# Selective-scan mixer, mixture-of-experts, differential attention and routed attention in fp32

A Trainium2 kernel in Tile, and a series of changes to it. Each change is traced through the code, then its result is given.

The kernel takes four batches through four phases, keeping each batch resident in SBUF as `xs[b]` and adding to it in place. TensorE writes projections, attention products and transposes to PSUM; VectorE and ScalarE read them out, normalise, gate and exponentiate; DMAs issued from sync and scalar load the weights, and sync stores the result. Every SBUF or PSUM pool gives each tag a fixed number of slots: a tile takes a slot at its first write and frees it after its last accessor. Semaphores are generated from the tracked reads and writes, so an instruction waits for its data and for the slot it writes. Softmaxes subtract the row maximum, and the gating of the last phase normalises its masked exponentials by their sum.

## The kernel

This version passes the check below.

~~~python
import math
from contextlib import ExitStack
import concourse.bass as bass
import concourse.tile as tile
from concourse import mybir
from concourse._compat import with_exitstack
from concourse.masks import make_causal_mask, make_identity
F32 = mybir.dt.float32
AF = mybir.ActivationFunctionType
ALU = mybir.AluOpType
AX = mybir.AxisListType
PSUM = bass.MemoryType.PSUM
DRAM = bass.MemoryType.DRAM
P = 128
B, T, C = 4, 1024, 128
NB = T // P
HALF = 512
LN_EPS = 1e-5
NS, DTR, DE = 16, 8, 256
NPROJ = DTR + 2 * NS
E, FF = 8, 512
NK = FF // P
H, HD = 8, 32
LAMBDA_INIT = 0.8 - 0.6 * math.exp(-0.3 * 1)
RMS_EPS = 1e-8
V_CW, V_CB, V_BDT, V_D, V_A = 0, 3, 4, 5, 6
NV = V_A + NS
def bc(ap, shape):
    return ap.unsqueeze(len(shape) - 1).to_broadcast(shape)
@with_exitstack
def model_kernel(ctx: ExitStack, tc: tile.TileContext, a: dict, out: bass.AP):
    nc = tc.nc
    const = ctx.enter_context(tc.tile_pool(name="const", bufs=1))
    small = ctx.enter_context(tc.tile_pool(name="small", bufs=3))
    x_d = a["x"].rearrange("b (n p) c -> b p n c", p=P)
    out_d = out.rearrange("b (n p) c -> b p n c", p=P)
    xs = [const.tile([P, NB, C], F32, name=f"x{b}") for b in range(B)]
    nc.sync.dma_start(xs[0], x_d[0])
    wa = tc.alloc_tile_pool(name="wa", bufs=1, side="right")
    def load(pool, name, shape, src, eng):
        t = pool.tile(shape, F32, name=name)
        eng.dma_start(t, src)
        return t
    vec = load(wa, "vec", [P, 2, NV], a["vec"].rearrange("(h p) v -> p h v", p=P), nc.scalar)
    w_in = load(wa, "w_in", [P, 2 * DE], a["w_in"], nc.scalar)
    w_x = load(wa, "w_x", [P, 2, NPROJ], a["w_x"].rearrange("(h p) r -> p h r", p=P), nc.scalar)
    w_dt = load(wa, "w_dt", [DTR, DE], a["w_dt"], nc.scalar)
    w_o = load(wa, "w_o", [P, 2, C], a["w_o"].rearrange("(h p) c -> p h c", p=P), nc.scalar)
    for b in range(1, B):
        nc.sync.dma_start(xs[b], x_d[b])
    gate_w = load(wa, "gate_w", [P, E], a["gate_w"], nc.sync)
    b1 = load(wa, "b1", [P, (E + 1) * NK], a["b1"], nc.sync)
    b2 = load(wa, "b2", [E + 1, C], a["b2"], nc.sync)
    w1 = wa.tile([P, E + 1, FF], F32, name="w1")
    w2 = wa.tile([P, E + 1, NK, C], F32, name="w2")
    nc.sync.dma_start(w1[:, 0:E, :], a["w1"].rearrange("e c f -> c e f"))
    nc.sync.dma_start(w1[:, E, :], a["sw1"])
    nc.sync.dma_start(w2[:, 0:E, :, :], a["w2"].rearrange("e (k p) c -> p e k c", p=P))
    nc.sync.dma_start(w2[:, E, :, :], a["sw2"].rearrange("(k p) c -> p k c", p=P))
    ident = const.tile([P, P], F32, name="ident")
    make_identity(nc, ident)
    eps = const.tile([P, 1], F32, name="eps")
    nc.vector.memset(eps, LN_EPS)
    before = const.tile([P, E, E], F32, name="before")
    nc.vector.memset(before, 0.0)
    for e in range(1, E):
        nc.vector.memset(before[:, e, 0:e], 1.0)
    sel = const.tile([E + 1, E, P], F32, name="sel")
    nc.vector.tensor_copy(sel, bc(ident[0 : E + 1, 0:E], [E + 1, E, P]))
    def ln_stats(src, n):
        st = small.tile([P, NB, 6], F32, name="ln_st")
        mv = small.tile([P, NB, 2], F32, name="ln_mv")
        for i in range(n):
            nc.vector.bn_stats(st[:, i, :], src[:, i, :])
            nc.vector.bn_aggr(mv[:, i, :], st[:, i, :])
        sd = small.tile([P, NB], F32, name="ln_sd")
        nc.scalar.activation(sd[:, 0:n], mv[:, 0:n, 1], AF.Sqrt, bias=eps)
        rs = small.tile([P, NB], F32, name="ln_rs")
        nc.vector.reciprocal(rs[:, 0:n], sd[:, 0:n])
        return mv, rs
    def layernorm(dst, src, n):
        mv, rs = ln_stats(src, n)
        for i in range(n):
            nc.vector.tensor_scalar(
                dst[:, i, :], src[:, i, :], mv[:, i, 0:1], rs[:, i : i + 1], ALU.subtract, ALU.mult
            )
    def add_layernorm(dst, src, n, pool):
        y = pool.tile([P, n, C], F32, name="ln_y")
        layernorm(y, src, n)
        nc.vector.tensor_tensor(dst, dst, y, ALU.add)
    def transpose_blocks(dst, src, n, pool, tag):
        for g in range(0, n, 4):
            ps = pool.tile([P, HALF], F32, name="tr_ps", tag=tag)
            m = min(4, n - g)
            for i in range(m):
                nc.tensor.transpose(ps[:, i * P : (i + 1) * P], src[:, g + i, :], ident)
            nc.scalar.copy(dst[:, g * P : (g + m) * P], ps[:, 0 : m * P])
    def top2(dst, v, n, pool):
        shape = [P, n, E, E]
        other = v.unsqueeze(2).to_broadcast(shape)
        own = v.unsqueeze(3).to_broadcast(shape)
        gt = pool.tile(shape, F32, name="t2_gt")
        eq = pool.tile(shape, F32, name="t2_eq")
        nc.vector.tensor_tensor(gt, other, own, ALU.is_gt)
        nc.vector.tensor_tensor(eq, other, own, ALU.is_equal)
        nc.vector.tensor_tensor(eq, eq, before.unsqueeze(1).to_broadcast(shape), ALU.mult)
        nc.vector.tensor_tensor(gt, gt, eq, ALU.add)
        rank = pool.tile([P, n, E], F32, name="t2_rank")
        nc.vector.tensor_reduce(rank, gt, AX.X, ALU.add)
        nc.vector.tensor_single_scalar(dst, rank, 2.0, ALU.is_lt)
    def normalized(dst, w, n, pool):
        s = pool.tile([P, n], F32, name="nm_s")
        nc.vector.tensor_reduce(s, w, AX.X, ALU.add)
        r = pool.tile([P, n], F32, name="nm_r")
        nc.vector.reciprocal(r, s)
        nc.vector.tensor_tensor(dst, w, bc(r, [P, n, E]), ALU.mult)
    with ExitStack() as ph:
        p1 = ph.enter_context(tc.tile_pool(name="m1", bufs=1))
        p2 = ph.enter_context(tc.tile_pool(name="m2", bufs=2))
        ps = ph.enter_context(tc.tile_pool(name="m_ps", bufs=4, space=PSUM))
        ps_y = ph.enter_context(tc.tile_pool(name="m_psy", bufs=1, space=PSUM))
        dr = ph.enter_context(tc.tile_pool(name="m_dram", bufs=2, space=DRAM))
        neg_a = wa.tile([P, 2, NS], F32, name="neg_a")
        nc.scalar.activation(neg_a, vec[:, :, V_A : V_A + NS], AF.Exp)
        nc.vector.tensor_scalar_mul(neg_a, neg_a, -1.0)
        for b in range(B):
            xn = p1.tile([P, NB, C], F32, name="m_xn")
            layernorm(xn, xs[b], NB)
            xnT = p1.tile([P, T], F32, name="m_xnT")
            transpose_blocks(xnT, xn, NB, ps, "mps")
            u = p1.tile([P, 2, T + 2], F32, name="m_u")
            nc.gpsimd.memset(u[:, :, 0:1], 0.0)
            nc.gpsimd.memset(u[:, :, T + 1 : T + 2], 0.0)
            zs = p2.tile([P, 2, T], F32, name="m_zs")
            for j in range(4):
                for h in range(2):
                    cols = slice(h * HALF, (h + 1) * HALF)
                    pp = ps.tile([P, HALF], F32, name="m_pp", tag="mps")
                    nc.tensor.matmul(pp, w_in[:, j * P : (j + 1) * P], xnT[:, cols], start=True, stop=True)
                    if j < 2:
                        nc.vector.tensor_copy(u[:, j, 1 + h * HALF : 1 + (h + 1) * HALF], pp)
                    else:
                        nc.scalar.activation(zs[:, j - 2, cols], pp, AF.Silu)
            uc = p2.tile([P, 2, T], F32, name="m_uc")
            for j in range(2):
                cv = p2.tile([P, T], F32, name="m_cv", tag="m_tmp")
                nc.vector.tensor_scalar_mul(cv, u[:, j, 0:T], vec[:, j, V_CW : V_CW + 1])
                for k in range(1, 3):
                    nc.vector.scalar_tensor_tensor(
                        cv, u[:, j, k : k + T], vec[:, j, V_CW + k : V_CW + k + 1], cv, ALU.mult, ALU.add
                    )
                nc.scalar.activation(uc[:, j, :], cv, AF.Silu, bias=vec[:, j, V_CB : V_CB + 1])
            proj = p1.tile([NPROJ, T], F32, name="m_proj")
            for h in range(2):
                cols = slice(h * HALF, (h + 1) * HALF)
                pp = ps.tile([P, HALF], F32, name="m_pp", tag="mps")
                for j in range(2):
                    nc.tensor.matmul(pp[0:NPROJ, :], w_x[:, j, :], uc[:, j, cols], start=j == 0, stop=j == 1)
                nc.scalar.copy(proj[:, cols], pp[0:NPROJ, :])
            bc_d = dr.tile([NPROJ, T], F32, name="m_bcd")
            nc.sync.dma_start(bc_d, proj)
            delta = p2.tile([P, 2, T], F32, name="m_delta")
            du = p2.tile([P, 2, T], F32, name="m_du")
            for j in range(2):
                ex = p2.tile([P, T], F32, name="m_ex", tag="m_tmp")
                lg = p2.tile([P, T], F32, name="m_lg", tag="m_lg", bufs=1)
                bdt = vec[:, j, V_BDT : V_BDT + 1]
                for h in range(2):
                    cols = slice(h * HALF, (h + 1) * HALF)
                    pp = ps.tile([P, HALF], F32, name="m_pp", tag="mps")
                    nc.tensor.matmul(pp, w_dt[:, j * P : (j + 1) * P], proj[0:DTR, cols], start=True, stop=True)
                    nc.scalar.activation(ex[:, cols], pp, AF.Abs, bias=bdt)
                    nc.vector.tensor_scalar(delta[:, j, cols], pp, bdt, 0.0, ALU.add, ALU.max)
                nc.scalar.activation(ex, ex, AF.Exp, scale=-1.0)
                nc.scalar.activation(lg, ex, AF.Ln, bias=1.0)
                nc.vector.tensor_tensor(delta[:, j, :], delta[:, j, :], lg, ALU.add)
                nc.vector.tensor_scalar(lg, ex, 1.0, -1.0, ALU.add, ALU.add)
                nc.vector.tensor_tensor(ex, ex, lg, ALU.subtract)
                nc.vector.tensor_tensor(delta[:, j, :], delta[:, j, :], ex, ALU.add)
                nc.vector.tensor_tensor(du[:, j, :], delta[:, j, :], uc[:, j, :], ALU.mult)
            y_ps = [ps_y.tile([P, T], F32, name=f"m_y{j}") for j in range(2)]
            for n in range(NS):
                bt = p2.tile([P, T], F32, name="m_bt")
                nc.sync.dma_start(bt, bc_d[DTR + n, :].partition_broadcast(P))
                ct = p2.tile([P, T], F32, name="m_ct")
                nc.sync.dma_start(ct, bc_d[DTR + NS + n, :].partition_broadcast(P))
                for j in range(2):
                    da = p2.tile([P, T], F32, name="m_da")
                    nc.scalar.activation(da, delta[:, j, :], AF.Exp, scale=neg_a[:, j, n : n + 1])
                    hb = p2.tile([P, T], F32, name="m_hb")
                    nc.vector.tensor_tensor(hb, du[:, j, :], bt, ALU.mult)
                    hh = p2.tile([P, T], F32, name="m_hh")
                    nc.vector.tensor_tensor_scan(hh, da, hb, 0.0, ALU.mult, ALU.add)
                    nc.vector.tensor_tensor(hb, hh, ct, ALU.mult)
                    for h in range(2):
                        cols = slice(h * HALF, (h + 1) * HALF)
                        nc.tensor.matmul(y_ps[j][:, cols], ident, hb[:, cols], start=n == 0, stop=n == NS - 1)
            y = uc
            for j in range(2):
                nc.vector.scalar_tensor_tensor(
                    y[:, j, :], uc[:, j, :], vec[:, j, V_D : V_D + 1], y_ps[j], ALU.mult, ALU.add
                )
                nc.vector.tensor_tensor(y[:, j, :], y[:, j, :], zs[:, j, :], ALU.mult)
            for g in range(2):
                po = ps.tile([P, 4, C], F32, name="m_po", tag="mps")
                for i in range(4):
                    t0 = (g * 4 + i) * P
                    for j in range(2):
                        nc.tensor.matmul(po[:, i, :], y[:, j, t0 : t0 + P], w_o[:, j, :], start=j == 0, stop=j == 1)
                add_layernorm(xs[b][:, g * 4 : g * 4 + 4, :], po, 4, small)
    wb = ctx.enter_context(tc.tile_pool(name="wb", bufs=1, reuse_waits="tile"))
    w_q = load(wb, "w_q", [P, 2 * H * HD], a["w_q"], nc.sync)
    w_kv = load(wb, "w_kv", [P, 4 * H * HD], a["w_kv"], nc.sync)
    w_out = load(wb, "w_out", [P, 4, C], a["w_out"].rearrange("(k p) c -> p k c", p=P), nc.sync)
    lams = load(wb, "lams", [P, 4, HD], a["lams"].partition_broadcast(P).rearrange("p (k d) -> p k d", k=4), nc.sync)
    gam = load(wb, "gam", [P, 1], a["gam"].unsqueeze(1), nc.sync)
    lnw = load(wb, "lnw", [P, 4, C], a["lnw"].partition_broadcast(P).rearrange("p (k d) -> p k d", k=4), nc.sync)
    sims = load(wb, "sims", [P, 2 * E], a["sims"], nc.sync)
    gates = load(wb, "gates", [P, 2 * E], a["gates"].partition_broadcast(P), nc.sync)
    ew = {}
    for nm in ("q_proj", "k_proj", "v_proj", "o_proj", "e_w1", "e_w2"):
        ew[nm] = load(wb, nm, [P, E, P], a[nm].rearrange("e c h -> c e h"), nc.sync)
    def expert_bcast(combT, e, cols, pool, tag):
        k = combT.shape[0]
        bp = pool.tile([P, HALF], F32, name="eb_ps", tag=tag)
        nc.tensor.matmul(bp, sel[0:k, e, :], combT[:, cols], start=True, stop=True)
        return bp
    def comb_transpose(dst, src, k, pool, tag):
        for g in range(2):
            tp = pool.tile([P, HALF], F32, name="ct_ps", tag=tag)
            for i in range(4):
                nc.tensor.transpose(tp[0:k, i * P : (i + 1) * P], src[:, g * 4 + i, :], ident)
            nc.scalar.copy(dst[:, g * HALF : (g + 1) * HALF], tp[0:k, :])
    with ExitStack() as ph:
        p1 = ph.enter_context(tc.tile_pool(name="f1", bufs=1))
        p2 = ph.enter_context(tc.tile_pool(name="f2", bufs=2))
        p3 = ph.enter_context(tc.tile_pool(name="f3", bufs=3))
        ps_h = ph.enter_context(tc.tile_pool(name="f_psh", bufs=3, space=PSUM))
        ps_b = ph.enter_context(tc.tile_pool(name="f_psb", bufs=2, space=PSUM))
        ps_y = ph.enter_context(tc.tile_pool(name="f_psy", bufs=2, space=PSUM))
        ps_t = ph.enter_context(tc.tile_pool(name="f_pst", bufs=1, space=PSUM))
        for b in range(B):
            xn = p2.tile([P, NB, C], F32, name="f_xn")
            layernorm(xn, xs[b], NB)
            xnT = p2.tile([P, T], F32, name="f_xnT")
            transpose_blocks(xnT, xn, NB, ps_t, "fpt")
            lg = ps_t.tile([P, NB, E], F32, name="f_lg", tag="fpt")
            for i in range(NB):
                nc.tensor.matmul(lg[:, i, :], xnT[:, i * P : (i + 1) * P], gate_w, start=True, stop=True)
            mx = p1.tile([P, NB], F32, name="f_mx")
            nc.vector.tensor_reduce(mx, lg, AX.X, ALU.max)
            pr = p1.tile([P, NB, E], F32, name="f_pr")
            nc.vector.tensor_tensor(pr, lg, bc(mx, [P, NB, E]), ALU.subtract)
            nc.scalar.activation(pr, pr, AF.Exp)
            s2 = p1.tile([P, NB, E], F32, name="f_s2")
            top2(s2, pr, NB, p1)
            nc.vector.tensor_tensor(pr, pr, s2, ALU.mult)
            comb = p1.tile([P, NB, E + 1], F32, name="f_comb")
            nc.vector.memset(comb[:, :, E : E + 1], 1.0)
            normalized(comb[:, :, 0:E], pr, NB, p1)
            combT = p2.tile([E + 1, T], F32, name="f_combT")
            comb_transpose(combT, comb, E + 1, ps_t, "fpt")
            for h in range(2):
                cols = slice(h * HALF, (h + 1) * HALF)
                yp = ps_y.tile([P, HALF], F32, name="f_yp")
                nc.tensor.matmul(yp, b2, combT[:, cols], start=True, stop=False)
                def up(e):
                    ht = p3.tile([P, NK, HALF], F32, name="f_ht")
                    for k in range(NK):
                        hp = ps_h.tile([P, HALF], F32, name="f_hp")
                        nc.tensor.matmul(hp, w1[:, e, k * P : (k + 1) * P], xnT[:, cols], start=True, stop=True)
                        i = e * NK + k
                        nc.scalar.activation(ht[:, k, :], hp, AF.Gelu, bias=b1[:, i : i + 1])
                    if e < E:
                        bp = expert_bcast(combT, e, cols, ps_b, "fpb")
                        nc.vector.tensor_tensor(ht, ht, bp.unsqueeze(1).to_broadcast([P, NK, HALF]), ALU.mult)
                    return ht
                ht = up(0)
                for e in range(E + 1):
                    nxt = up(e + 1) if e < E else None
                    for k in range(NK):
                        nc.tensor.matmul(
                            yp, w2[:, e, k, :], ht[:, k, :], start=False, stop=e == E and k == NK - 1
                        )
                    ht = nxt
                yT = p2.tile([P, 4, P], F32, name="f_yT")
                nc.vector.tensor_copy(yT.rearrange("p a c -> p (a c)"), yp)
                tp = ps_t.tile([P, 4, C], F32, name="f_tp", tag="fpt")
                for i in range(4):
                    nc.tensor.transpose(tp[:, i, :], yT[:, i, :], ident)
                add_layernorm(xs[b][:, h * 4 : h * 4 + 4, :], tp, 4, small)
    wa.release()
    with ExitStack() as ph:
        p1 = ph.enter_context(tc.tile_pool(name="d1", bufs=1))
        p2 = ph.enter_context(tc.tile_pool(name="d2", bufs=2))
        ps_s = ph.enter_context(tc.tile_pool(name="d_pss", bufs=3, space=PSUM))
        ps_t = ph.enter_context(tc.tile_pool(name="d_pst", bufs=1, space=PSUM))
        ps_v = ph.enter_context(tc.tile_pool(name="d_psv", bufs=1, space=PSUM))
        lm = p1.tile([P, 2, HD], F32, name="d_lm")
        nc.vector.tensor_tensor(lm, lams[:, 0:4:2, :], lams[:, 1:4:2, :], ALU.mult)
        le = p1.tile([P, 2], F32, name="d_le")
        nc.vector.tensor_reduce(le, lm, AX.X, ALU.add)
        nc.scalar.activation(le, le, AF.Exp)
        nlam = p1.tile([P, 1], F32, name="d_nlam")
        nc.vector.tensor_tensor(nlam, le[:, 1:2], le[:, 0:1], ALU.subtract)
        nc.vector.tensor_scalar_add(nlam, nlam, -LAMBDA_INIT)
        rows = p1.tile([P, 4], F32, name="d_rows")
        nc.vector.memset(rows, 0.0)
        for r in range(4):
            nc.vector.memset(rows[r * HD : (r + 1) * HD, r : r + 1], 1.0)
        for k in range(4):
            nc.vector.tensor_scalar(w_out[:, k, :], w_out[:, k, :], gam, 1.0 - LAMBDA_INIT, ALU.mult, ALU.mult)
        for b in range(B):
            xn = p1.tile([P, NB, C], F32, name="d_xn")
            layernorm(xn, xs[b], NB)
            xnT = p1.tile([P, T], F32, name="d_xnT")
            transpose_blocks(xnT, xn, NB, ps_v, "dpv")
            qT = p1.tile([P, 4, T], F32, name="d_qT")
            kT = p1.tile([P, 4, T], F32, name="d_kT")
            for j in range(4):
                for h in range(2):
                    cols = slice(h * HALF, (h + 1) * HALF)
                    for dst, w, sc in ((qT, w_q, HD**-0.5), (kT, w_kv, 1.0)):
                        pp = ps_v.tile([P, HALF], F32, name="d_pp", tag="dpv")
                        nc.tensor.matmul(pp, w[:, j * P : (j + 1) * P], xnT[:, cols], start=True, stop=True)
                        nc.vector.tensor_scalar_mul(dst[:, j, cols], pp, sc)
            v = p1.tile([P, NB, 2 * H * HD], F32, name="d_v")
            for i in range(NB):
                pp = ps_v.tile([P, HALF], F32, name="d_pp", tag="dpv")
                nc.tensor.matmul(pp, xnT[:, i * P : (i + 1) * P], w_kv[:, 2 * H * HD :], start=True, stop=True)
                nc.scalar.copy(v[:, i, :], pp)
            oT = p1.tile([P, 4, T], F32, name="d_oT")
            r12 = p1.tile([P, NB, H, 2], F32, name="d_r12")
            def head_queries(h):
                qz = []
                for s in range(2):
                    j, r = (2 * h + s) // 4, (2 * h + s) % 4
                    t = p2.tile([P, T], F32, name="d_qz", bufs=4)
                    nc.scalar.mul(t, qT[:, j, :], rows[:, r : r + 1])
                    qz.append(t)
                return qz
            def scores(h, qb, qz):
                pe, se = [], small.tile([P, 2], F32, name="d_se", bufs=6)
                for s in range(2):
                    sp = ps_s.tile([P, T], F32, name="d_sp")
                    for c in range(2):
                        cols = slice(c * HALF, (c + 1) * HALF)
                        nc.tensor.matmul(
                            sp[:, cols],
                            qz[s][:, qb * P : (qb + 1) * P],
                            kT[:, h // 2, cols],
                            start=True,
                            stop=True,
                        )
                    m = small.tile([P, 1], F32, name="d_m", bufs=6)
                    nc.vector.tensor_reduce(m, sp, AX.X, ALU.max, negate=True)
                    pt = p2.tile([P, T], F32, name=f"d_pt{s}", tag=f"d_pt{s}", bufs=3 - s)
                    nc.scalar.activation(pt, sp, AF.Exp, bias=m, accum_out=se[:, s : s + 1])
                    pe.append(pt)
                rr = r12[:, qb, h, :]
                nc.vector.reciprocal(rr, se)
                cf = small.tile([P, 1], F32, name="d_cf", bufs=6)
                nc.vector.tensor_scalar(cf, rr[:, 1:2], se[:, 0:1], nlam, ALU.mult, ALU.mult)
                nc.vector.scalar_tensor_tensor(pe[0], pe[1], cf, pe[0], ALU.mult, ALU.add)
                return pe[0]
            def values(h, qb, pw, wT):
                qi = qb % 4
                for c in range(2):
                    tp = ps_t.tile([P, 4, P], F32, name="d_tp")
                    for i in range(4):
                        kb = c * 4 + i
                        nc.tensor.transpose(tp[:, i, :], pw[:, kb * P : (kb + 1) * P], ident)
                    nc.scalar.copy(wT[:, c * 4 : c * 4 + 4, qi * P : (qi + 1) * P], tp)
                if qi < 3:
                    return
                o0 = h % 2 * 64
                op = ps_v.tile([P, HALF], F32, name="d_op", tag="dpv")
                for kb in range(NB):
                    nc.tensor.matmul(
                        op[o0 : o0 + 64, :],
                        v[:, kb, h * 64 : (h + 1) * 64],
                        wT[:, kb, :],
                        start=kb == 0,
                        stop=kb == NB - 1,
                    )
                q0 = (qb - 3) * P
                nc.vector.tensor_copy(oT[o0 : o0 + 64, h // 2, q0 : q0 + HALF], op[o0 : o0 + 64, :])
            wait, wT = None, None
            for h in range(H):
                qz = head_queries(h)
                for qb in range(NB):
                    pw = scores(h, qb, qz)
                    if wait is not None:
                        values(*wait)
                    if qb % 4 == 0:
                        wT = p2.tile([P, NB, HALF], F32, name="d_wT")
                    wait = (h, qb, pw, wT)
            values(*wait)
            at = qT.rearrange("p j t -> p (j t)").rearrange("p (n h d) -> p n h d", h=H, d=2 * HD)
            ss = p1.tile([P, NB, H], F32, name="d_ss")
            for i in range(NB):
                tp = ps_v.tile([P, H, 2 * HD], F32, name="d_tp2", tag="dpv")
                for j in range(4):
                    nc.tensor.transpose(tp[:, 2 * j : 2 * j + 2, :].rearrange("p a c -> p (a c)"), oT[:, j, i * P : (i + 1) * P], ident)
                nc.vector.tensor_tensor(at[:, i, :, :], tp, bc(r12[:, i, :, 0], [P, H, 2 * HD]), ALU.mult)
                sq = p2.tile([P, H, 2 * HD], F32, name="d_sq", tag="d_pt1")
                nc.scalar.activation(sq, at[:, i, :, :], AF.Square)
                nc.vector.tensor_reduce(ss[:, i, :], sq, AX.X, ALU.add)
            nc.scalar.activation(ss, ss, AF.Sqrt, scale=1.0 / (2 * HD))
            nc.vector.tensor_scalar_add(ss, ss, RMS_EPS)
            rn = p1.tile([P, NB, H], F32, name="d_rn")
            nc.vector.reciprocal(rn, ss)
            aT = oT
            for i in range(NB):
                nc.vector.tensor_tensor(at[:, i, :, :], at[:, i, :, :], bc(rn[:, i, :], [P, H, 2 * HD]), ALU.mult)
                tp = ps_v.tile([P, 4, P], F32, name="d_tp3", tag="dpv")
                for j in range(4):
                    nc.tensor.transpose(tp[:, j, :], at[:, i, 2 * j : 2 * j + 2, :].rearrange("p a c -> p (a c)"), ident)
                nc.scalar.copy(aT[:, :, i * P : (i + 1) * P], tp)
            for g in range(2):
                po = ps_v.tile([P, 4, C], F32, name="d_po", tag="dpv")
                for i in range(4):
                    t0 = (g * 4 + i) * P
                    for j in range(4):
                        nc.tensor.matmul(po[:, i, :], aT[:, j, t0 : t0 + P], w_out[:, j, :], start=j == 0, stop=j == 3)
                add_layernorm(xs[b][:, g * 4 : g * 4 + 4, :], po, 4, small)
    with ExitStack() as ph:
        p1 = ph.enter_context(tc.tile_pool(name="r1", bufs=1))
        p2 = ph.enter_context(tc.tile_pool(name="r2", bufs=2))
        ps = ph.enter_context(tc.tile_pool(name="r_ps", bufs=4, space=PSUM))
        ps_2 = ph.enter_context(tc.tile_pool(name="r_ps2", bufs=2, space=PSUM))
        causal = p1.tile([P, P], F32, name="causal")
        make_causal_mask(nc, causal, mask_val=-3.0e38)
        ones = p1.tile([P, P], F32, name="ones")
        nc.vector.memset(ones, 1.0)
        sq = p1.tile([P, 2 * E], F32, name="r_sq")
        nc.vector.tensor_tensor(sq, sims, sims, ALU.mult)
        cs = ps.tile([P, 2 * E], F32, name="r_cs", tag="rps")
        nc.tensor.matmul(cs, ones, sq, start=True, stop=True)
        nc.scalar.activation(sq, cs, AF.Sqrt)
        nc.vector.tensor_scalar_max(sq, sq, 1e-12)
        rq = p1.tile([P, 2 * E], F32, name="r_rq")
        nc.vector.reciprocal(rq, sq)
        simn = p1.tile([P, 2 * E], F32, name="r_simn")
        nc.vector.tensor_tensor(simn, sims, rq, ALU.mult)
        nc.scalar.activation(gates, gates, AF.Sigmoid)
        def affine(t, k):
            for o, op in ((0, ALU.mult), (1, ALU.add)):
                w = lnw[:, k + o, :].unsqueeze(1).to_broadcast([P, NB, C])
                nc.vector.tensor_tensor(t, t, w, op)
        def gating(rw, nT, n, k):
            sq = p2.tile([P, NB, C], F32, name="g_sq", tag="r_big")
            nc.scalar.activation(sq, n, AF.Square)
            nn = p1.tile([P, NB], F32, name="g_nn")
            nc.vector.tensor_reduce(nn, sq, AX.X, ALU.add)
            nc.scalar.activation(nn, nn, AF.Sqrt)
            nc.vector.tensor_scalar_max(nn, nn, 1e-12)
            rn = p1.tile([P, NB], F32, name="g_rn")
            nc.vector.reciprocal(rn, nn)
            lp = ps.tile([P, NB, E], F32, name="g_lp", tag="rps")
            for i in range(NB):
                nc.tensor.matmul(lp[:, i, :], nT[:, i * P : (i + 1) * P], simn[:, k * E : (k + 1) * E], start=True, stop=True)
            l = p1.tile([P, NB, E], F32, name="g_l")
            nc.vector.tensor_tensor(l, lp, bc(rn, [P, NB, E]), ALU.mult)
            nc.vector.tensor_tensor(l, l, gates[:, k * E : (k + 1) * E].unsqueeze(1).to_broadcast([P, NB, E]), ALU.subtract)
            on = p1.tile([P, NB, E], F32, name="g_on")
            nc.vector.tensor_single_scalar(on, l, 0.0, ALU.is_gt)
            no = p1.tile([P, NB], F32, name="g_no")
            nc.vector.tensor_reduce(no, on, AX.X, ALU.max)
            nc.vector.tensor_single_scalar(no, no, 0.0, ALU.is_equal)
            t2 = p1.tile([P, NB, E], F32, name="g_t2")
            top2(t2, l, NB, p1)
            nc.vector.tensor_tensor(t2, t2, bc(no, [P, NB, E]), ALU.mult)
            nc.vector.tensor_tensor(on, on, t2, ALU.max)
            nc.vector.tensor_scalar_max(l, l, 0.0)
            nc.scalar.activation(l, l, AF.Exp)
            nc.vector.tensor_tensor(l, l, on, ALU.mult)
            normalized(rw, l, NB, p1)
        SC = P**-0.5
        for b in range(B):
            xin = p1.tile([P, NB, C], F32, name="r_xin", bufs=2)
            layernorm(xin, xs[b], NB)
            n1 = p1.tile([P, NB, C], F32, name="r_n", bufs=2)
            layernorm(n1, xin, NB)
            affine(n1, 0)
            nT = p1.tile([P, T], F32, name="r_nT", bufs=2)
            transpose_blocks(nT, n1, NB, ps, "rps")
            rw = p1.tile([P, NB, E], F32, name="r_rw", bufs=2)
            gating(rw, nT, n1, 0)
            def scaled_T(dst, src, i):
                sc = p2.tile([P, E, C], F32, name="r_sc", tag="r_big")
                nc.vector.tensor_tensor(
                    sc, src.unsqueeze(1).to_broadcast([P, E, C]), bc(rw[:, i, :], [P, E, C]), ALU.mult
                )
                tp = ps_2.tile([P, E, P], F32, name="r_tp", tag="rps2")
                for e in range(E):
                    nc.tensor.transpose(tp[:, e, :], sc[:, e, :], ident)
                nc.scalar.copy(dst, tp)
            nsT = p1.tile([P, E, T], F32, name="r_nsT")
            for i in range(NB):
                scaled_T(nsT[:, :, i * P : (i + 1) * P], n1[:, i, :], i)
            qkv = {}
            for nm in ("q_proj", "k_proj", "v_proj"):
                t = p1.tile([P, T], F32, name=f"r_{nm}")
                for h in range(2):
                    cols = slice(h * HALF, (h + 1) * HALF)
                    pp = ps.tile([P, HALF], F32, name="r_pp", tag="rps")
                    for e in range(E):
                        nc.tensor.matmul(pp, ew[nm][:, e, :], nsT[:, e, cols], start=e == 0, stop=e == E - 1)
                    nc.vector.tensor_copy(t[:, cols], pp)
                qkv[nm] = t
            q, k = qkv["q_proj"], qkv["k_proj"]
            v = p1.tile([P, NB * P], F32, name="r_v", bufs=2)
            transpose_blocks(v, qkv["v_proj"].rearrange("p (n c) -> p n c", c=P), NB, ps, "rps")
            hs = p1.tile([P, NB, C], F32, name="r_hs", bufs=2)
            for qb in range(NB):
                nk = (qb + 1) * P
                sp = ps_2.tile([P, T], F32, name="r_sp", tag="rps2")
                for c in range(0, nk, HALF):
                    cols = slice(c, min(c + HALF, nk))
                    nc.tensor.matmul(sp[:, cols], q[:, qb * P : nk], k[:, cols], start=True, stop=True)
                nc.vector.tensor_tensor(sp[:, qb * P : nk], sp[:, qb * P : nk], causal, ALU.add)
                m = small.tile([P, 1], F32, name="r_m")
                nc.vector.tensor_reduce(m, sp[:, 0:nk], AX.X, ALU.max)
                nc.vector.tensor_scalar_mul(m, m, -SC)
                pt = p2.tile([P, T], F32, name="r_pt")
                se = small.tile([P, 1], F32, name="r_se")
                nc.scalar.activation(pt[:, 0:nk], sp[:, 0:nk], AF.Exp, bias=m, scale=SC, accum_out=se)
                ri = small.tile([P, 1], F32, name="r_ri")
                nc.vector.reciprocal(ri, se)
                tp = ps_2.tile([P, T], F32, name="r_tp", tag="rps2")
                for kb in range(qb + 1):
                    nc.tensor.transpose(tp[:, kb * P : (kb + 1) * P], pt[:, kb * P : (kb + 1) * P], ident)
                pT = p2.tile([P, T], F32, name="r_pT")
                nc.scalar.copy(pT[:, 0:nk], tp[:, 0:nk])
                op = ps.tile([P, P], F32, name="r_op", tag="rps")
                for kb in range(qb + 1):
                    kc = slice(kb * P, (kb + 1) * P)
                    nc.tensor.matmul(op, pT[:, kc], v[:, kc], start=kb == 0, stop=kb == qb)
                at = p2.tile([P, P], F32, name="r_at")
                nc.vector.tensor_scalar_mul(at, op, ri)
                asT = p2.tile([P, E, P], F32, name="r_asT")
                scaled_T(asT, at, qb)
                po = ps.tile([P, C], F32, name="r_po", tag="rps")
                for e in range(E):
                    nc.tensor.matmul(po, asT[:, e, :], ew["o_proj"][:, e, :], start=e == 0, stop=e == E - 1)
                nc.vector.tensor_tensor(hs[:, qb, :], po, xin[:, qb, :], ALU.add)
            n2 = p1.tile([P, NB, C], F32, name="r_n", bufs=2)
            layernorm(n2, hs, NB)
            affine(n2, 2)
            nT = p1.tile([P, T], F32, name="r_nT", bufs=2)
            transpose_blocks(nT, n2, NB, ps, "rps")
            rw2 = p1.tile([P, NB, E], F32, name="r_rw2", bufs=2)
            gating(rw2, nT, n2, 1)
            rT = p1.tile([E, T], F32, name="r_rT", bufs=2)
            comb_transpose(rT, rw2, E, ps, "rps")
            for h in range(2):
                cols = slice(h * HALF, (h + 1) * HALF)
                yp = ps_2.tile([P, HALF], F32, name="r_yp", tag="rps2")
                def up(e):
                    ip = ps.tile([P, HALF], F32, name="r_ip", tag="rps")
                    nc.tensor.matmul(ip, ew["e_w1"][:, e, :], nT[:, cols], start=True, stop=True)
                    it = p2.tile([P, HALF], F32, name="r_it", bufs=3)
                    nc.scalar.activation(it, ip, AF.Gelu)
                    bp = expert_bcast(rT, e, cols, ps, "rps")
                    nc.vector.tensor_tensor(it, it, bp, ALU.mult)
                    return it
                it = up(0)
                for e in range(E):
                    nxt = up(e + 1) if e < E - 1 else None
                    nc.tensor.matmul(yp, ew["e_w2"][:, e, :], it, start=e == 0, stop=e == E - 1)
                    it = nxt
                yT = p2.tile([P, 4, P], F32, name="r_yT")
                nc.vector.tensor_copy(yT.rearrange("p a c -> p (a c)"), yp)
                tp = ps.tile([P, 4, C], F32, name="r_tp2", tag="rps")
                for i in range(4):
                    nc.tensor.transpose(tp[:, i, :], yT[:, i, :], ident)
                blk = slice(h * 4, h * 4 + 4)
                nc.vector.tensor_tensor(hs[:, blk, :], hs[:, blk, :], tp, ALU.add)
                add_layernorm(xs[b][:, blk, :], hs[:, blk, :], 4, small)
                nc.sync.dma_start(out_d[b, :, blk, :], xs[b][:, blk, :])
def kernel(**inputs):
    import numpy as np
    import concourse.bacc as bacc
    from concourse.bass_utils import run_bass_kernel_spmd as run
    def L0(n):
        return np.asarray(inputs["L0_" + n])
    def L1(n):
        return np.asarray(inputs["L1_" + n])
    w_x = L0("attn_W_xproj")
    nb = 2 * NS
    arrays = {
        "x": L0("attn_x"),
        "w_in": L0("attn_W_in").T,
        "vec": np.concatenate(
            [
                L0("attn_conv_w")[:, 0, :],
                L0("attn_conv_b")[:, None],
                L0("attn_b_dt")[:, None],
                L0("attn_D")[:, None],
                L0("attn_A_log"),
            ],
            axis=1,
        ),
        "w_x": np.concatenate([w_x[nb:], w_x[:nb]], axis=0).T,
        "w_dt": L0("attn_W_dt").T,
        "w_o": L0("attn_W_out").T,
        "gate_w": L0("ffn_gate_w").T,
        "w1": L0("ffn_W1"),
        "sw1": L0("ffn_sW1"),
        "b1": np.concatenate([L0("ffn_b1"), L0("ffn_sb1")[None]], axis=0).reshape(-1, P).T,
        "w2": L0("ffn_W2"),
        "sw2": L0("ffn_sW2"),
        "b2": np.concatenate([L0("ffn_b2"), L0("ffn_sb2")[None]], axis=0),
        "w_q": L1("attn_Wq"),
        "w_kv": L1("attn_Wkv"),
        "w_out": L1("attn_Wout"),
        "lams": np.concatenate([L1("attn_lambda_" + n) for n in ("q1", "k1", "q2", "k2")]),
        "gam": np.concatenate([L1("attn_gamma")] * 2),
        "lnw": np.concatenate([L1("ffn_" + n) for n in ("ln1_w", "ln1_b", "ln2_w", "ln2_b")]),
        "sims": np.concatenate([L1("ffn_smha_sim"), L1("ffn_moe_sim")], axis=1),
        "gates": np.concatenate([L1("ffn_smha_gates"), L1("ffn_moe_gates")]),
        "q_proj": L1("ffn_q_proj"),
        "k_proj": L1("ffn_k_proj"),
        "v_proj": L1("ffn_v_proj"),
        "o_proj": L1("ffn_o_proj"),
        "e_w1": L1("ffn_w1"),
        "e_w2": L1("ffn_w2"),
    }
    arrays = {n: np.ascontiguousarray(v) for n, v in arrays.items()}
    nc = bacc.Bacc("TRN2", target_bir_lowering=False, num_devices=1)
    args = {
        n: nc.dram_tensor(f"in_{n}_dram", v.shape, mybir.dt.from_np(v.dtype), kind="ExternalInput").ap()
        for n, v in arrays.items()
    }
    res = nc.dram_tensor("out_dram", (B, T, C), F32, kind="ExternalOutput").ap()
    with tile.TileContext(nc) as tc:
        model_kernel(tc, args, res)
    r = run(nc, [{f"in_{n}_dram": v for n, v in arrays.items()}], core_ids=[0])
    return r.results[0]["out_dram"]
~~~

## The check

Each version is built for the chip and then run in the instruction-level simulator with its race detector on. The run must end, and the outputs must be finite and agree with the reference within bounds. A version can fail by a data race (a PSUM bank conflict among them), a semaphore race, a deadlock, NaN or inf, wrong values, a read of memory that it has not written, or a refusal by the build. The simulator fills memory that was never written with NaN and refuses most reads of bytes that still belong to an earlier tile. Tile gives a tile its slot at its first write; tiles of one tag take their slots in the order in which the code first writes them, while other ready work may be reordered; a deadlock over slots is found when the kernel is built.

## Change 1, to the kernel above

~~~diff
--- before.py
+++ after.py
@@ -28,7 +28,7 @@
 def bc(ap, shape):
     return ap.unsqueeze(len(shape) - 1).to_broadcast(shape)
 @with_exitstack
-def model_kernel(ctx: ExitStack, tc: tile.TileContext, a: dict, out: bass.AP):
+def model_kernel(ctx: ExitStack, tc: tile.TileContext, a: dict, out: bass.AP, phases: int = 4):
     nc = tc.nc
     const = ctx.enter_context(tc.tile_pool(name="const", bufs=1))
     small = ctx.enter_context(tc.tile_pool(name="small", bufs=3))
@@ -42,7 +42,7 @@
         eng.dma_start(t, src)
         return t
     vec = load(wa, "vec", [P, 2, NV], a["vec"].rearrange("(h p) v -> p h v", p=P), nc.scalar)
-    w_in = load(wa, "w_in", [P, 2 * DE], a["w_in"], nc.scalar)
+    w_in = load(wa, "w_in", [P, 2 * DE * 1], a["w_in"][:, 0 : 2 * DE], nc.scalar)
     w_x = load(wa, "w_x", [P, 2, NPROJ], a["w_x"].rearrange("(h p) r -> p h r", p=P), nc.scalar)
     w_dt = load(wa, "w_dt", [DTR, DE], a["w_dt"], nc.scalar)
     w_o = load(wa, "w_o", [P, 2, C], a["w_o"].rearrange("(h p) c -> p h c", p=P), nc.scalar)
@@ -239,7 +239,7 @@
         ps_b = ph.enter_context(tc.tile_pool(name="f_psb", bufs=2, space=PSUM))
         ps_y = ph.enter_context(tc.tile_pool(name="f_psy", bufs=2, space=PSUM))
         ps_t = ph.enter_context(tc.tile_pool(name="f_pst", bufs=1, space=PSUM))
-        for b in range(B):
+        for b in range(B if phases > 1 else 0):
             xn = p2.tile([P, NB, C], F32, name="f_xn")
             layernorm(xn, xs[b], NB)
             xnT = p2.tile([P, T], F32, name="f_xnT")
@@ -310,7 +310,7 @@
             nc.vector.memset(rows[r * HD : (r + 1) * HD, r : r + 1], 1.0)
         for k in range(4):
             nc.vector.tensor_scalar(w_out[:, k, :], w_out[:, k, :], gam, 1.0 - LAMBDA_INIT, ALU.mult, ALU.mult)
-        for b in range(B):
+        for b in range(B if phases > 2 else 0):
             xn = p1.tile([P, NB, C], F32, name="d_xn")
             layernorm(xn, xs[b], NB)
             xnT = p1.tile([P, T], F32, name="d_xnT")
@@ -477,7 +477,7 @@
             nc.vector.tensor_tensor(l, l, on, ALU.mult)
             normalized(rw, l, NB, p1)
         SC = P**-0.5
-        for b in range(B):
+        def batch(b):
             xin = p1.tile([P, NB, C], F32, name="r_xin", bufs=2)
             layernorm(xin, xs[b], NB)
             n1 = p1.tile([P, NB, C], F32, name="r_n", bufs=2)
@@ -487,6 +487,7 @@
             transpose_blocks(nT, n1, NB, ps, "rps")
             rw = p1.tile([P, NB, E], F32, name="r_rw", bufs=2)
             gating(rw, nT, n1, 0)
+            yield
             def scaled_T(dst, src, i):
                 sc = p2.tile([P, E, C], F32, name="r_sc", tag="r_big")
                 nc.vector.tensor_tensor(
@@ -499,9 +500,11 @@
             nsT = p1.tile([P, E, T], F32, name="r_nsT")
             for i in range(NB):
                 scaled_T(nsT[:, :, i * P : (i + 1) * P], n1[:, i, :], i)
+                if i % 4 == 3:
+                    yield
             qkv = {}
             for nm in ("q_proj", "k_proj", "v_proj"):
-                t = p1.tile([P, T], F32, name=f"r_{nm}")
+                t = p1.tile([P, T], F32, name=f"r_{nm}", bufs=1 if nm == "v_proj" else 2)
                 for h in range(2):
                     cols = slice(h * HALF, (h + 1) * HALF)
                     pp = ps.tile([P, HALF], F32, name="r_pp", tag="rps")
@@ -510,9 +513,9 @@
                     nc.vector.tensor_copy(t[:, cols], pp)
                 qkv[nm] = t
             q, k = qkv["q_proj"], qkv["k_proj"]
-            v = p1.tile([P, NB * P], F32, name="r_v", bufs=2)
+            v = p1.tile([P, NB * P], F32, name="r_v")
             transpose_blocks(v, qkv["v_proj"].rearrange("p (n c) -> p n c", c=P), NB, ps, "rps")
-            hs = p1.tile([P, NB, C], F32, name="r_hs", bufs=2)
+            hs = p1.tile([P, NB, C], F32, name="r_hs")
             for qb in range(NB):
                 nk = (qb + 1) * P
                 sp = ps_2.tile([P, T], F32, name="r_sp", tag="rps2")
@@ -545,6 +548,7 @@
                 for e in range(E):
                     nc.tensor.matmul(po, asT[:, e, :], ew["o_proj"][:, e, :], start=e == 0, stop=e == E - 1)
                 nc.vector.tensor_tensor(hs[:, qb, :], po, xin[:, qb, :], ALU.add)
+                yield
             n2 = p1.tile([P, NB, C], F32, name="r_n", bufs=2)
             layernorm(n2, hs, NB)
             affine(n2, 2)
@@ -554,6 +558,7 @@
             gating(rw2, nT, n2, 1)
             rT = p1.tile([E, T], F32, name="r_rT", bufs=2)
             comb_transpose(rT, rw2, E, ps, "rps")
+            yield
             for h in range(2):
                 cols = slice(h * HALF, (h + 1) * HALF)
                 yp = ps_2.tile([P, HALF], F32, name="r_yp", tag="rps2")
@@ -570,6 +575,8 @@
                     nxt = up(e + 1) if e < E - 1 else None
                     nc.tensor.matmul(yp, ew["e_w2"][:, e, :], it, start=e == 0, stop=e == E - 1)
                     it = nxt
+                    if e % 4 == 3:
+                        yield
                 yT = p2.tile([P, 4, P], F32, name="r_yT")
                 nc.vector.tensor_copy(yT.rearrange("p a c -> p (a c)"), yp)
                 tp = ps.tile([P, 4, C], F32, name="r_tp2", tag="rps")
@@ -579,6 +586,20 @@
                 nc.vector.tensor_tensor(hs[:, blk, :], hs[:, blk, :], tp, ALU.add)
                 add_layernorm(xs[b][:, blk, :], hs[:, blk, :], 4, small)
                 nc.sync.dma_start(out_d[b, :, blk, :], xs[b][:, blk, :])
+        AHEAD = 12
+        live, b = [], 0
+        last = B if phases > 3 else 0
+        while live or b < last:
+            if b < last and (not live or len(live) < 2 and live[-1][1] >= AHEAD):
+                live.append([batch(b), 0])
+                b += 1
+            for g in list(live):
+                g[1] += 1
+                if next(g[0], g) is g:
+                    live.remove(g)
+        if phases < 4:
+            for b in range(B):
+                nc.sync.dma_start(out_d[b], xs[b])
 def kernel(**inputs):
     import numpy as np
     import concourse.bacc as bacc
~~~

The last phase's batch loop becomes a generator `batch`, driven two at a time with `AHEAD = 12`, with `r_v` and `r_hs` cut to one slot, `r_q_proj` and `r_k_proj` given two, and a `phases` argument added. Two things are to be checked: whether the one `r_hs` slot is freed for the next batch's first `hs` write, and whether `rps2` keeps a usable slot while `yp` spans a `yield`.

A `batch` generator yields 16 times, so it ends in step 17; `qb = 0` is step 4 and the last read of `hs` is in step 17. The second batch starts in pass 13 beside the first one's step 13, so its first `hs` write stands in pass 16, before the first batch's step 17. That write waits for the one `r_hs` slot. Step 17 comes next in code and needs a `tp` of tag `rps`, where the waiting `po` holds one of four slots, and `ln_st` with three slots. Neither depends on the waiting write, so step 17 is scheduled and frees `r_hs`.

One `yp` is live from step 13 to 15, the next from 15 to 17, each holding one of two `rps2` slots. Meanwhile the second batch writes eight `r_tp`, each emptied by `nc.scalar.copy(dst, tp)`. Then `sp` ends at the Exp before `tp` transposes `pt`, and `tp` ends at the copy into `pT` before `scaled_T`. These need one slot at a time, and one is left.

Verdict: it passes the check.

Result: the version passed the check.

## Change 2, to the kernel above

~~~diff
--- before.py
+++ after.py
@@ -28,7 +28,7 @@
 def bc(ap, shape):
     return ap.unsqueeze(len(shape) - 1).to_broadcast(shape)
 @with_exitstack
-def model_kernel(ctx: ExitStack, tc: tile.TileContext, a: dict, out: bass.AP):
+def model_kernel(ctx: ExitStack, tc: tile.TileContext, a: dict, out: bass.AP, phases: int = 4):
     nc = tc.nc
     const = ctx.enter_context(tc.tile_pool(name="const", bufs=1))
     small = ctx.enter_context(tc.tile_pool(name="small", bufs=3))
@@ -42,7 +42,7 @@
         eng.dma_start(t, src)
         return t
     vec = load(wa, "vec", [P, 2, NV], a["vec"].rearrange("(h p) v -> p h v", p=P), nc.scalar)
-    w_in = load(wa, "w_in", [P, 2 * DE], a["w_in"], nc.scalar)
+    w_in = load(wa, "w_in", [P, 2 * DE * 1], a["w_in"][:, 0 : 2 * DE], nc.scalar)
     w_x = load(wa, "w_x", [P, 2, NPROJ], a["w_x"].rearrange("(h p) r -> p h r", p=P), nc.scalar)
     w_dt = load(wa, "w_dt", [DTR, DE], a["w_dt"], nc.scalar)
     w_o = load(wa, "w_o", [P, 2, C], a["w_o"].rearrange("(h p) c -> p h c", p=P), nc.scalar)
@@ -239,7 +239,7 @@
         ps_b = ph.enter_context(tc.tile_pool(name="f_psb", bufs=2, space=PSUM))
         ps_y = ph.enter_context(tc.tile_pool(name="f_psy", bufs=2, space=PSUM))
         ps_t = ph.enter_context(tc.tile_pool(name="f_pst", bufs=1, space=PSUM))
-        for b in range(B):
+        for b in range(B if phases > 1 else 0):
             xn = p2.tile([P, NB, C], F32, name="f_xn")
             layernorm(xn, xs[b], NB)
             xnT = p2.tile([P, T], F32, name="f_xnT")
@@ -293,9 +293,9 @@
     with ExitStack() as ph:
         p1 = ph.enter_context(tc.tile_pool(name="d1", bufs=1))
         p2 = ph.enter_context(tc.tile_pool(name="d2", bufs=2))
-        ps_s = ph.enter_context(tc.tile_pool(name="d_pss", bufs=3, space=PSUM))
+        ps_s = ph.enter_context(tc.tile_pool(name="d_pss", bufs=2, space=PSUM))
         ps_t = ph.enter_context(tc.tile_pool(name="d_pst", bufs=1, space=PSUM))
-        ps_v = ph.enter_context(tc.tile_pool(name="d_psv", bufs=1, space=PSUM))
+        ps_v = ph.enter_context(tc.tile_pool(name="d_psv", bufs=2, space=PSUM))
         lm = p1.tile([P, 2, HD], F32, name="d_lm")
         nc.vector.tensor_tensor(lm, lams[:, 0:4:2, :], lams[:, 1:4:2, :], ALU.mult)
         le = p1.tile([P, 2], F32, name="d_le")
@@ -310,7 +310,7 @@
             nc.vector.memset(rows[r * HD : (r + 1) * HD, r : r + 1], 1.0)
         for k in range(4):
             nc.vector.tensor_scalar(w_out[:, k, :], w_out[:, k, :], gam, 1.0 - LAMBDA_INIT, ALU.mult, ALU.mult)
-        for b in range(B):
+        for b in range(B if phases > 2 else 0):
             xn = p1.tile([P, NB, C], F32, name="d_xn")
             layernorm(xn, xs[b], NB)
             xnT = p1.tile([P, T], F32, name="d_xnT")
@@ -477,7 +477,7 @@
             nc.vector.tensor_tensor(l, l, on, ALU.mult)
             normalized(rw, l, NB, p1)
         SC = P**-0.5
-        for b in range(B):
+        for b in range(B if phases > 3 else 0):
             xin = p1.tile([P, NB, C], F32, name="r_xin", bufs=2)
             layernorm(xin, xs[b], NB)
             n1 = p1.tile([P, NB, C], F32, name="r_n", bufs=2)
@@ -579,6 +579,9 @@
                 nc.vector.tensor_tensor(hs[:, blk, :], hs[:, blk, :], tp, ALU.add)
                 add_layernorm(xs[b][:, blk, :], hs[:, blk, :], 4, small)
                 nc.sync.dma_start(out_d[b, :, blk, :], xs[b][:, blk, :])
+        if phases < 4:
+            for b in range(B):
+                nc.sync.dma_start(out_d[b], xs[b])
 def kernel(**inputs):
     import numpy as np
     import concourse.bacc as bacc
~~~

The change gives `d_pss` two buffers instead of three and `d_psv` two instead of one, adds a `phases` argument that defaults to 4, and loads `w_in` through a full-width slice. Two things are to be checked: whether `d_pss`, `d_pst` and `d_psv` together fit the eight PSUM banks, and whether each `d_sp` is released by its readers in time for the `scores` calls that reuse its slot.

A `d_sp` tile is `[P, T]` in fp32, 4096 bytes per partition. The Trainium skill, "PSUM — Partial Sum Buffer", gives eight banks of 2 KiB per partition, so two `d_sp` slots take four banks. `d_tp` is `[P, 4, P]`, one bank in one slot. Every `dpv` tile has 512 fp32 per partition, so its two slots take two banks. The sum is seven of eight.

Each `sp` is written by two matmuls and read by the `tensor_reduce` with `negate=True` and by the Exp activation, both in the same trip of `s`. After that `pt` carries the data. Exp needs a `pt` slot: `d_pt0` has three, and only the previous block's `pe[0]`, kept for `values`, is live beside the new one. `d_pt1` has two and ends at `scalar_tensor_tensor` in the same call. So no reader of `sp` waits on a later `scores` call, and for its slot a third `sp` waits only for an earlier Exp.

With `phases` at 4 every range stays `B`, and the `w_in` slice is all 512 columns.

Verdict: it passes the check.

Result: the version passed the check.

## Change 3, on top of change 2

~~~diff
--- before.py
+++ after.py
@@ -293,9 +293,9 @@
     with ExitStack() as ph:
         p1 = ph.enter_context(tc.tile_pool(name="d1", bufs=1))
         p2 = ph.enter_context(tc.tile_pool(name="d2", bufs=2))
-        ps_s = ph.enter_context(tc.tile_pool(name="d_pss", bufs=2, space=PSUM))
+        ps_s = ph.enter_context(tc.tile_pool(name="d_pss", bufs=3, space=PSUM))
         ps_t = ph.enter_context(tc.tile_pool(name="d_pst", bufs=1, space=PSUM))
-        ps_v = ph.enter_context(tc.tile_pool(name="d_psv", bufs=2, space=PSUM))
+        ps_v = ph.enter_context(tc.tile_pool(name="d_psv", bufs=1, space=PSUM))
         lm = p1.tile([P, 2, HD], F32, name="d_lm")
         nc.vector.tensor_tensor(lm, lams[:, 0:4:2, :], lams[:, 1:4:2, :], ALU.mult)
         le = p1.tile([P, 2], F32, name="d_le")
~~~

The change sets `d_pss` back to three buffers and `d_psv` back to one, leaving the rest of the version as it is. Two things are to be checked: whether the two-bank `d_sp` tiles and the tiles of `d_pst` and `d_psv` fit the eight PSUM banks, and whether every tile of tag `dpv` is fully read before the next one needs the single slot.

A `d_sp` row of `T` = 1024 fp32 is 4096 bytes, which is two of the 2 KiB banks that the Trainium skill, "PSUM — Partial Sum Buffer", counts as eight per partition. Three slots take six banks. `d_tp` with 4 × 128 fp32 takes one and the single `dpv` slot takes one. The sum is exactly eight.

Tag `dpv` serves these tiles in turn. `tr_ps` gets four transposes and then `nc.scalar.copy`. `d_pp` gets one matmul and then `tensor_scalar_mul` or `nc.scalar.copy`. `d_op` gets eight matmuls over `kb` and then `tensor_copy` into `oT`. `d_tp2` is read by the multiply into `at`, `d_tp3` by the copy into `aT`, and `d_po` by `add_layernorm`.

In each case the readers stand before the next `dpv` tile's first write and put their results in SBUF. No writer of a `dpv` tile takes another open `dpv` tile as operand; the `d_tp` transposes in `values` use `ps_t`. Each tile therefore frees the slot without needing its successor.

Verdict: it passes the check.

Result: the version passed the check.

## Change 4, on top of change 1

~~~diff
--- before.py
+++ after.py
@@ -512,10 +512,11 @@
                         nc.tensor.matmul(pp, ew[nm][:, e, :], nsT[:, e, cols], start=e == 0, stop=e == E - 1)
                     nc.vector.tensor_copy(t[:, cols], pp)
                 qkv[nm] = t
+                yield
             q, k = qkv["q_proj"], qkv["k_proj"]
-            v = p1.tile([P, NB * P], F32, name="r_v")
+            v = p1.tile([P, NB * P], F32, name="r_v", bufs=2)
             transpose_blocks(v, qkv["v_proj"].rearrange("p (n c) -> p n c", c=P), NB, ps, "rps")
-            hs = p1.tile([P, NB, C], F32, name="r_hs")
+            hs = xin
             for qb in range(NB):
                 nk = (qb + 1) * P
                 sp = ps_2.tile([P, T], F32, name="r_sp", tag="rps2")
~~~

The change adds a `yield` after each of the three projections, gives `r_v` two slots, and makes `hs` another name for `xin` instead of a tile of its own. Two things are to be checked: whether every read of `xin` as the residual precedes its overwriting through `hs`, and whether the first writes in `r_xin`, `r_n` and `rps2` can proceed in order under the shifted interleaving of two batches.

`xin[:, qb, :]` is read by `layernorm(n1, xin, NB)` in step 1 and then once more, by `nc.vector.tensor_tensor(hs[:, qb, :], po, xin[:, qb, :], ALU.add)`. That instruction reads block `qb` and writes the same block elementwise; no later residual add reads a block already overwritten. `layernorm(n2, hs, NB)` comes after all eight.

A batch now takes 20 steps: `qb = 0` is step 7, `n2` is step 15, the last `hs` read is step 20. Batch 1 starts in pass 13. Batch 0 ends in pass 20, and batch 2 starts in pass 25, when batch 1 has made 12 steps, so two `r_xin` slots cover the live batches. Tag `r_n` is written as batch 0's `n1`, batch 1's `n1` in pass 13, batch 0's `n2` in pass 15; the first of these is last read in step 3, so its slot serves the third.

`yp` spans steps 16 to 18 and 18 to 20. Batch 1 then runs its projections on `rps`, and in pass 19 its `sp`, `tp` and `r_tp`, each emptied before the next, in the other `rps2` slot.

Verdict: it passes the check.

Result: the version passed the check.

## Change 5, to the kernel above

~~~diff
--- before.py
+++ after.py
@@ -320,10 +320,10 @@
             for j in range(4):
                 for h in range(2):
                     cols = slice(h * HALF, (h + 1) * HALF)
-                    for dst, w, sc in ((qT, w_q, HD**-0.5), (kT, w_kv, 1.0)):
+                    for dst, w in ((qT, w_q), (kT, w_kv)):
                         pp = ps_v.tile([P, HALF], F32, name="d_pp", tag="dpv")
                         nc.tensor.matmul(pp, w[:, j * P : (j + 1) * P], xnT[:, cols], start=True, stop=True)
-                        nc.vector.tensor_scalar_mul(dst[:, j, cols], pp, sc)
+                        nc.vector.tensor_copy(dst[:, j, cols], pp)
             v = p1.tile([P, NB, 2 * H * HD], F32, name="d_v")
             for i in range(NB):
                 pp = ps_v.tile([P, HALF], F32, name="d_pp", tag="dpv")
~~~

The change copies both projections out of `pp` with `tensor_copy`, where `qT` was previously multiplied by `HD**-0.5` and `kT` by 1.0. Two things are to be checked: whether the scores that reach `AF.Exp` in `scores` carry the scale that the reference applies, and whether each `pp` is copied into its `dst[:, j, cols]` before the single `dpv` slot is written again.

The host passes `"w_q": L1("attn_Wq")` unscaled, and the passing kernel multiplies `qT` by `HD**-0.5`, which is 0.177 for `HD` = 32. Now `nc.vector.tensor_copy(dst[:, j, cols], pp)` stores the raw product. Next, `nc.scalar.mul(t, qT[:, j, :], rows[:, r : r + 1])` multiplies by `rows`, which holds 0.0 and 1.0. The matmul with `kT` follows, and `nc.scalar.activation(pt, sp, AF.Exp, bias=m, accum_out=se[:, s : s + 1])` gives no scale.

The exponents are therefore 5.66 times those of the reference. Subtracting the maximum shifts them and dividing by the sum normalises them, but the ratio of any two weights is raised to the power 5.66. The later RMS step rescales each head's whole output and cannot restore the weights.

At the `dpv` slot the order holds: one matmul writes `pp`, one `tensor_copy` reads it, and the next `pp` waits for that read. The data arrive intact but unscaled, so the softmax rows of differential attention are too peaked and the outputs are wrong.

Verdict: it gives wrong values.

Result: the version gave wrong values.

~~~text
output 0 (4, 1024, 128): relative error 5.464e-01 (under 2e-2 is asked for); farthest at (3, 898, 116): 7.2881927490234375 for -0.8117209076881409
~~~

## Change 6, to the kernel above

~~~diff
--- before.py
+++ after.py
@@ -510,9 +510,9 @@
                     nc.vector.tensor_copy(t[:, cols], pp)
                 qkv[nm] = t
             q, k = qkv["q_proj"], qkv["k_proj"]
-            v = p1.tile([P, NB * P], F32, name="r_v", bufs=2)
+            v = p1.tile([P, NB * P], F32, name="r_v")
             transpose_blocks(v, qkv["v_proj"].rearrange("p (n c) -> p n c", c=P), NB, ps, "rps")
-            hs = p1.tile([P, NB, C], F32, name="r_hs", bufs=2)
+            hs = p1.tile([P, NB, C], F32, name="r_hs")
             for qb in range(NB):
                 nk = (qb + 1) * P
                 sp = ps_2.tile([P, T], F32, name="r_sp", tag="rps2")
~~~

The change drops `bufs=2` from `r_v` and `r_hs`, so each takes the one buffer of pool `r1`, while the batch loop stays sequential. Two things are to be checked: whether the last matmul that reads `v` is ordered before the next batch's `transpose_blocks` refills it, and whether the last reads of `hs` in `add_layernorm` precede the next batch's first `hs` write.

`v` is written by two `nc.scalar.copy` calls in `transpose_blocks`, 512 columns each, and read by `nc.tensor.matmul(op, pT[:, kc], v[:, kc], start=kb == 0, stop=kb == qb)`. The last read is at `qb = 7`, `kb = 7`. The next batch's first copy into `v` needs the one `r_v` slot, which is freed only after that matmul, so the copy waits on it.

`hs` is first written at `qb = 0` and last read at `h = 1`, where `add_layernorm(xs[b][:, blk, :], hs[:, blk, :], 4, small)` reads it through `bn_stats` and `tensor_scalar` into `ln_y`. The next batch's `qb = 0` add needs the one `r_hs` slot and waits for those reads.

The loop over `b` traces one whole batch before the next, so every tile of batch `b` comes before batch `b + 1`'s tile of the same tag. No step of batch `b` needs anything that batch `b + 1` writes. Both waits are met by work already ahead in code, and no circle can form; early work of the next batch up to these writes can still overlap.

Verdict: it passes the check.

Result: the version passed the check.

## Change 7, on top of change 4

~~~diff
--- before.py
+++ after.py
@@ -587,11 +587,11 @@
                 nc.vector.tensor_tensor(hs[:, blk, :], hs[:, blk, :], tp, ALU.add)
                 add_layernorm(xs[b][:, blk, :], hs[:, blk, :], 4, small)
                 nc.sync.dma_start(out_d[b, :, blk, :], xs[b][:, blk, :])
-        AHEAD = 12
+        AHEAD = 9
         live, b = [], 0
         last = B if phases > 3 else 0
         while live or b < last:
-            if b < last and (not live or len(live) < 2 and live[-1][1] >= AHEAD):
+            if b < last and (not live or live[-1][1] >= AHEAD):
                 live.append([batch(b), 0])
                 b += 1
             for g in list(live):
~~~

The change lowers `AHEAD` from 12 to 9 and drops the `len(live) < 2` condition, so the driver starts a batch on the newest one's step count alone. Two things are to be checked: whether a third batch's `xin` can obtain an `r_xin` slot when it is first written, and whether the oldest batch's remaining `ln_st` and `rps` tiles can be written in their tags' order.

A batch of the version it starts from takes 20 steps, with `qb = 0` in step 7 and the last read of `hs` in step 20. `AHEAD = 9` starts batch 1 in pass 10 and, with only the newest count tested, batch 2 in pass 19. In that pass batch 0 makes step 19, batch 1 makes step 10, then batch 2 makes step 1. Because `hs` is `xin`, batches 0 and 1 hold both `r_xin` slots, and batch 2's `layernorm(xin, xs[b], NB)` finds none.

Its first `ln_st` can be written from `xs[b]`. The second, of `layernorm(n1, xin, NB)`, reads the missing `xin`, and so the `rps` tiles that transpose `n1` also stay unwritten.

Batch 0 has only step 20 left. It stands after batch 2's step 1 and needs a `tp` of tag `rps`, then an `ln_st`; both must follow batch 2's unwritten tiles of those tags. Batch 1's step 11 needs an `rps` tile for `op` and is stuck the same way. So batch 0 never makes its last `hs` read, no `r_xin` slot is freed, and batch 2 waits for one.

Verdict: it deadlocks.

Result: the version deadlocked.

~~~text
DeadlockException: Deadlock detected!
Tile r_xin_15962 (needed by I-15985, InstTensorScalarPtr from kernel.py::84) is waiting for a slot of tag 'r_xin' (without tag= or offset=, a tile's tag is its name) of pool 'r1' (bufs=2); all of that tag's slots are held by r_xin_14530, r_xin_15006.
If the tiles on a line above must be live at the same time, raise bufs= for their tag or give some of them another tag.
  line 659, in kernel: with tile.TileContext(nc) as tc:
~~~

## Change 8, on top of change 3

~~~diff
--- before.py
+++ after.py
@@ -478,14 +478,14 @@
             normalized(rw, l, NB, p1)
         SC = P**-0.5
         for b in range(B if phases > 3 else 0):
-            xin = p1.tile([P, NB, C], F32, name="r_xin", bufs=2)
+            xin = p1.tile([P, NB, C], F32, name="r_xin")
             layernorm(xin, xs[b], NB)
-            n1 = p1.tile([P, NB, C], F32, name="r_n", bufs=2)
+            n1 = p1.tile([P, NB, C], F32, name="r_n")
             layernorm(n1, xin, NB)
             affine(n1, 0)
-            nT = p1.tile([P, T], F32, name="r_nT", bufs=2)
+            nT = p1.tile([P, T], F32, name="r_nT")
             transpose_blocks(nT, n1, NB, ps, "rps")
-            rw = p1.tile([P, NB, E], F32, name="r_rw", bufs=2)
+            rw = p1.tile([P, NB, E], F32, name="r_rw")
             gating(rw, nT, n1, 0)
             def scaled_T(dst, src, i):
                 sc = p2.tile([P, E, C], F32, name="r_sc", tag="r_big")
~~~

The change drops `bufs=2` from `r_xin`, `r_rw` and the first allocations of `r_n` and `r_nT`, while the later `n2` and `nT` allocations keep it. Two things are to be checked: whether tags `r_n` and `r_nT` stay valid when their allocations state different `bufs`, and whether the last readers of `xin` and `rw` finish before the next batch refills the single slots.

Pool `p1` of this phase is opened with `bufs=1`, and a tile without `tag=` takes its name as its tag. `n1 = p1.tile([P, NB, C], F32, name="r_n")` therefore sets up tag `r_n` with one slot. In the same trip, `n2 = p1.tile([P, NB, C], F32, name="r_n", bufs=2)` asks for that tag with two. Tiles of one tag share one set of `bufs` slots, so the tag cannot have both counts. The pool refuses the `n2` call while the kernel is being built, in the trip `b = 0`.

Tag `r_nT` has the same split: its first allocation now takes one slot and `nT = p1.tile([P, T], F32, name="r_nT", bufs=2)` asks for two. That is a second fault, but its line stands below the `n2` line and is not reached.

`r_xin` and `r_rw` are each allocated at one place, so their counts agree. Their last readers, the residual add and `scaled_T` at `qb = 7`, come before the next trip's first writes, so single slots would serve. The build stops at `n2` all the same.

Verdict: the build refuses it.

Result: the version was refused by the build.

~~~text
AssertionError: In a pool, same tags must have the same bufs, align_bytes and offset, but bufs 2 != 1 or align_bytes 32 != 32 or offset None != None for r_n
  line 641, in kernel: model_kernel(tc, args, res)
  line 548, in model_kernel: n2 = p1.tile([P, NB, C], F32, name="r_n", bufs=2)
~~~

## Change 9, on top of change 4

~~~diff
--- before.py
+++ after.py
@@ -500,11 +500,9 @@
             nsT = p1.tile([P, E, T], F32, name="r_nsT")
             for i in range(NB):
                 scaled_T(nsT[:, :, i * P : (i + 1) * P], n1[:, i, :], i)
-                if i % 4 == 3:
-                    yield
             qkv = {}
             for nm in ("q_proj", "k_proj", "v_proj"):
-                t = p1.tile([P, T], F32, name=f"r_{nm}", bufs=1 if nm == "v_proj" else 2)
+                t = p1.tile([P, T], F32, name=f"r_{nm}")
                 for h in range(2):
                     cols = slice(h * HALF, (h + 1) * HALF)
                     pp = ps.tile([P, HALF], F32, name="r_pp", tag="rps")
~~~

The change removes the `yield` inside the `nsT` loop and gives `r_q_proj` and `r_k_proj` one slot each, leaving `AHEAD = 12`. Two things are to be checked: whether a batch's last reads of `q` and `k` come before the next batch first writes those tags under the new step count, and whether `rps2` can serve all eight `scaled_T` calls while another batch's `yp` is open.

Without the `yield` in the `nsT` loop, which was reached twice, a batch takes 18 steps: step 2 holds all eight `scaled_T` calls and `q_proj`, step 3 `k_proj`, step 5 `qb = 0`, step 12 `qb = 7`, step 13 `n2`. Batch 1 starts in pass 13, after batch 0 has made step 12. Batch 0's last matmul on `q` and `k` is in that step. Batch 1 first writes `r_q_proj` in pass 14 and `r_k_proj` in pass 15, so the single slots are already past their last readers in code. Batch 2 starts in pass 25, after batch 1's step 12, with the same distance.

In pass 14 batch 0's step 14 opens `yp`, which holds one of two `rps2` slots until `tensor_copy` reads it in step 16. Batch 1's eight `r_tp` follow one another through the other slot. Each is emptied by `nc.scalar.copy(dst, tp)` into `nsT`, whose slot batch 0 last read in step 4.

The second `yp` spans steps 16 to 18. In pass 17 batch 1's `sp`, `tp` and `r_tp` are each read out before the next is written, so one slot is enough.

Verdict: it passes the check.

Result: the version passed the check.

## Change 10, on top of change 4

~~~diff
--- before.py
+++ after.py
@@ -587,11 +587,11 @@
                 nc.vector.tensor_tensor(hs[:, blk, :], hs[:, blk, :], tp, ALU.add)
                 add_layernorm(xs[b][:, blk, :], hs[:, blk, :], 4, small)
                 nc.sync.dma_start(out_d[b, :, blk, :], xs[b][:, blk, :])
-        AHEAD = 12
+        AHEAD = 6
         live, b = [], 0
         last = B if phases > 3 else 0
         while live or b < last:
-            if b < last and (not live or len(live) < 2 and live[-1][1] >= AHEAD):
+            if b < last and (not live or live[-1][1] >= AHEAD):
                 live.append([batch(b), 0])
                 b += 1
             for g in list(live):
~~~

The change lowers `AHEAD` from 12 to 6 and drops the `len(live) < 2` condition from the driver loop. Two things are to be checked: whether the first writes of `r_n`, ordered across the live batches, leave the oldest batch able to write its `n2`, and whether the two `r_xin` slots suffice for the batches live together while `hs` names the same tile as `xin`.

With 20 steps per batch, `AHEAD = 6` starts batch 1 in pass 7 and batch 2 in pass 13, where batch 0 makes step 13, which is `qb = 6`. Tag `r_n` is then written in the order: batch 0's `n1`, batch 1's `n1`, batch 2's `n1` in pass 13, batch 0's `n2` in pass 15. Batch 0's `n1` is last read in step 3, so a slot is free for batch 2's. But `layernorm(n1, xin, NB)` must first read batch 2's `xin`, and `n2` cannot pass ahead of that `n1`.

`xin` lives on as `hs` until step 20. In pass 13 batches 0 and 1 hold both `r_xin` slots, so batch 2's `layernorm(xin, xs[b], NB)` waits for one of them to end.

Batch 2's `rps` tiles for transposing `n1` wait with it. Batch 0's step 14 and batch 1's step 8 stand after them in code, and each needs an `op` of tag `rps`, which must follow. So neither batch goes on to step 20, no `r_xin` slot is released, and batch 2 cannot write `xin`. The circle is closed.

Verdict: it deadlocks.

Result: the version deadlocked.

~~~text
DeadlockException: Deadlock detected!
Tile r_xin_15503 (needed by I-15526, InstTensorScalarPtr from kernel.py::84) is waiting for a slot of tag 'r_xin' (without tag= or offset=, a tile's tag is its name) of pool 'r1' (bufs=2); all of that tag's slots are held by r_xin_14530, r_xin_14868.
If the tiles on a line above must be live at the same time, raise bufs= for their tag or give some of them another tag.
  line 659, in kernel: with tile.TileContext(nc) as tc:
~~~
